# A change to a kernel

A Trainium2 kernel in raw Bass. Each change is traced through the code before it is run; then its result is given, and at the end why.

## The inputs

From the reference program:

~~~python
kernel_name = 'mk_prb_d4_jaxref_r8_1f27cb'
~~~

The reference program's inputs, by name, type and shape:

~~~text
L0_attn_hidden_states: float32 [8, 256, 128]
L0_attn_Wq: float32 [128, 128]
L0_attn_Wk: float32 [128, 128]
L0_attn_Wv: float32 [128, 128]
L0_attn_Wlr: float32 [32, 128]
L0_attn_Wg: float32 [128, 128]
L0_attn_Wo: float32 [128, 128]
L0_attn_cq: float32 [128, 4]
L0_attn_ck: float32 [128, 4]
L0_attn_cv: float32 [128, 4]
L0_attn_W_in_init: float32 [1, 4, 16, 8]
L0_attn_W_out_init: float32 [1, 4, 16, 8]
L0_attn_ln_g: float32 [8]
L0_attn_ln_b: float32 [8]
L0_ffn_ternary_weight: int32 [128, 128]
L0_ffn_bias: float32 [128]
L0_ffn_act_scale: float32 []
L1_attn_W_DQ: float32 [64, 8]
L1_attn_W_UQ: float32 [8, 64]
L1_attn_W_DKV: float32 [128, 8]
L1_attn_W_UKV: float32 [16, 128]
L1_attn_W_QR: float32 [64, 8]
L1_attn_W_KR: float32 [64, 8]
L1_attn_W_O: float32 [8, 8]
L1_attn_q_norm_w: float32 [8]
L1_attn_k_norm_w: float32 [8]
L1_ffn_gate_w: float32 [8, 128]
L1_ffn_expert_w1: float32 [8, 128, 256]
L1_ffn_expert_w2: float32 [8, 256, 128]
L1_ffn_ln_gamma: float32 [128]
L1_ffn_ln_beta: float32 [128]
L2_attn_wq: float32 [128, 128]
L2_attn_wk: float32 [128, 128]
L2_attn_wv: float32 [128, 128]
L2_attn_wo: float32 [128, 128]
L2_attn_bo: float32 [128]
L2_ffn_Wg: float32 [16, 128]
L2_ffn_bg: float32 [16]
L2_ffn_Wgu: float32 [16, 128, 256]
L2_ffn_bgu: float32 [16, 256]
L2_ffn_Wd: float32 [16, 128, 128]
L2_ffn_bd: float32 [16, 128]
L3_attn_g1: float32 [128]
L3_attn_b1: float32 [128]
L3_attn_Wa: float32 [128, 128]
L3_attn_ba: float32 [128]
L3_attn_Wb: float32 [128, 128]
L3_attn_bb: float32 [128]
L3_attn_Wc: float32 [128, 128]
L3_attn_bc: float32 [128]
L3_attn_g2: float32 [128]
L3_attn_b2: float32 [128]
L3_attn_W1: float32 [128, 512]
L3_attn_bm1: float32 [512]
L3_attn_W2: float32 [512, 128]
L3_attn_bm2: float32 [128]
L3_ffn_w_gate: float32 [352, 128]
L3_ffn_w_up: float32 [352, 128]
L3_ffn_w_down: float32 [128, 352]
~~~

## The kernel

This version passes the check below. Parts that the changes do not touch are left out, as marked.

~~~python
import math
from contextlib import ExitStack
import concourse.bass as bass
from concourse import mybir
ALU = mybir.AluOpType
ACT = mybir.ActivationFunctionType
AX = mybir.AxisListType
F32 = mybir.dt.float32
BF16 = mybir.dt.bfloat16
F32R = mybir.dt.float32r
I32 = mybir.dt.int32
B, L, D = 8, 256, 128
H = 16
HD = D // H
P = 128
NT = B * L // P
TPB = L // P
N = B * L
CH = 512
# ... lines 20 to 22 left out
def rep(ap, axis, n):
    shape = list(ap.shape)
    return ap.unsqueeze(axis).to_broadcast(shape[:axis] + [n] + shape[axis:])
# ... lines 26 to 33 left out
        self.engine, self.semaphore, self.base, self.turn, self.count = engine, semaphore, 0, 0, 0
# ... lines 35 to 39 left out
    def then(self, instruction):
        self.mark(instruction)
        self.settle()
    def enter(self, i, per_turn):
        self.base, self.count, self.turn, self.per_turn = self.base + self.count, 0, i * per_turn, per_turn
    def leave(self, turns):
        assert self.count == self.per_turn, (self.count, self.per_turn)
        self.base, self.count, self.turn = self.base + turns * self.per_turn, 0, 0
# ... lines 48 to 54 left out
        self.eye16 = self.keep("eye16", [P, P], BF16)
# ... lines 56 to 58 left out
    def sem(self, name):
        self.sems.append(self.nc.alloc_semaphore(name=name))
        return self.sems[-1]
# ... lines 62 to 105 left out
def layer_norm(core, name, src, dst, dstT, eps, gain=None, shift=None, ready=None, loads=(), zero=()):
    nc = core.nc
    with ExitStack() as local:
        def sb(n, shape, dtype=F32):
            return local.enter_context(nc.sbuf_tensor(f"{name}_{n}", shape, dtype))
# ... lines 111 to 170 left out
CK = 16
NCK = L // CK
DI = 4
# ... lines 174 to 177 left out
HH = H // 2
# ... lines 179 to 182 left out
        def sb(n, shape, dtype=F32):
            return local.enter_context(core.nc.sbuf_tensor(f"l0_{n}", shape, dtype))
        self.core, self.weights_dram = core, weights_dram
# ... lines 186 to 188 left out
        self.weights = sb("weights", [D, SLOTS, 48])
        self.taps, self.tap_last = sb("taps", [P, 3, TAPS]), sb("tap_last", [P, 3])
        self.first = sb("first", [P, 2, DI])
        self.ln_g, self.ln_b = sb("ln_g", [P, HD]), sb("ln_b", [P, HD])
        self.rows = [sb(f"rows{j}", [P, NCK, B, 2, CK]) for j in range(3)]
# ... lines 194 to 224 left out
        order.then(pool.affine_select(out=self.norm_back[:, :, :], in_=self.norm_back[:, :, :], compare_op=ALU.not_equal, fill=1.0,
                                      base=0, pattern=[[-H, B], [-1, H], [0, HD]], channel_multiplier=1))
# ... lines 227 to 231 left out
        for at in range(4):
# ... lines 233 to 235 left out
        order.then(pool.affine_select(out=self.token_sel[:, :, :, :], in_=self.token_sel[:, :, :, :], compare_op=ALU.not_equal,
                                      fill=1.0, base=0, pattern=[[-64, 2], [-1, HH], [-HH, 8]], channel_multiplier=1))
# ... lines 238 to 243 left out
        order.then(pool.affine_select(out=self.later[:, :], in_=self.later[:, :], compare_op=ALU.is_gt, fill=0.0,
                                      base=0, pattern=[[-1, P]], channel_multiplier=1))
        for sign, base in ((1, 0), (-1, CK - 1)):
# ... lines 247 to 249 left out
        for j, weights in enumerate((self.w_in, self.w_out)):
# ... lines 251 to 263 left out
def l0_project(core, fast):
    nc = core.nc
    BANKS = 4
    SETS = 8
    with ExitStack() as local:
        def sb(n, shape):
            return local.enter_context(nc.sbuf_tensor(f"l0p_{n}", shape, F32))
# ... lines 271 to 281 left out
        v_ready, silued, squared, summed = (core.sem(f"l0p_{n}") for n in ("v_ready", "silued", "squared", "summed"))
# ... lines 283 to 476 left out
def l0_scan(core, fast):
# ... lines 478 to 480 left out
    SET = 2 * STATE
    RATE_IN, RATE_OUT = 0, 1
    with ExitStack() as local:
        def sb(n, shape):
            return local.enter_context(nc.sbuf_tensor(f"l0s_{n}", shape, F32))
# ... lines 486 to 489 left out
        SETS = ("own", "out", "in")
# ... lines 491 to 510 left out
        def sem(n):
            return core.sem(f"l0s_{n}")
        drawn = sem("drawn")
        scored, down, exped, ready = ({n: sem(f"{n}_{x}") for n in SETS} for x in ("scored", "down", "exped", "ready"))
# ... lines 515 to 528 left out
        with nc.Block() as block:
            @block.tensor
            def _(pe):
# ... lines 532 to 543 left out
                def add(first, count, toks, c, shares):
                    for g in range(2):
                        for b4 in range(4):
                            rows = slice(32 * b4, 32 * b4 + 32)
                            sums = w_ps[:, b4, first * SET:(first + count) * SET].rearrange("p (w g s) -> p w g s", w=count, g=2)
# ... lines 549 to 616 left out
            def _(act):
                def exponent(n, c, part=slice(0, 2 * SET), scale=1.0):
                    act.wait_ge(down[n], c + 1)
                    nc.scalar.activation(exp_ps[n][:, part], shifted[n][:, part], ACT.Exp, scale=scale).then_inc(exped[n], 1)
# ... lines 621 to 670 left out
            def _(dve):
                order = Order(dve, dve_order)
                def lower(n, c, size, part=slice(0, 2)):
                    dve.wait_ge(scored[n], c + 1)
                    cols = slice(part.start * SET, part.stop * SET)
                    tops = top[n][:, cols.start // size:cols.stop // size]
# ... lines 677 to 690 left out
                def mask(weights, which):
                    sums = w_ps[:, :, which * SET:(which + 1) * SET].rearrange("p b (g s) -> p b g s", g=2)
                    return nc.vector.tensor_tensor(weights[:, :, :, :].rearrange("p g b s -> p b g s"), sums,
                                                   rep(rep(fast.w_mask[:, :, :].rearrange("p h i -> p (h i)"), 1, 2), 1, 4), ALU.mult)
# ... lines 695 to 728 left out
def l0_finish(core, fast, w_gate_dram, w_out_dram, ternary_dram, bias_dram, act_scale_dram):
# ... lines 730 to 734 left out
    BANKS, PER_BANK = 4, NCK // 4
    with ExitStack() as local:
        def sb(n, shape, dtype=F32):
            return local.enter_context(nc.sbuf_tensor(f"l0f_{n}", shape, dtype))
# ... lines 739 to 751 left out
        heads = ps("heads", [D, BANKS, PER_BANK, 2, 4, CK])
# ... lines 753 to 762 left out
        with nc.Block() as block:
# ... lines 764 to 813 left out
            def _(dve):
# ... lines 815 to 847 left out
                for bank in range(BANKS):
                    dve.wait_ge(spread, bank + 1)
# ... lines 850 to 860 left out
MASKED = -1e30
E1, F1 = 8, 256
G1 = E1 + 2 * D
class Route:
    PARTS = 4
    def __init__(self, core, local, stage, experts, choices, columns, drams):
        def sb(n, shape, dtype=F32):
            return local.enter_context(core.nc.sbuf_tensor(f"{stage}r_{n}", shape, dtype))
        self.core, self.experts, self.choices = core, experts, choices
        self.tiles = NT * choices + experts - 1
        self.rows_dram, self.done_dram = drams
        self.sent = [sb(f"sent{i}", [P, NT, columns]) for i in range(choices)]
        self.xn = self.sent[0][:, :, 0:D]
        self.rows = sb("rows", [P, self.tiles, columns])
        self.ranks, self.carry = sb("ranks", [P, experts]), sb("carry", [P, experts, NT])
        self.before, self.all = sb("before", [P, P]), sb("all", [P, P])
# ... lines 877 to 883 left out
        self.at, self.slot = sb("at", [P, choices, NT]), [sb(f"slot{i}", [P, NT], I32) for i in range(choices)]
# ... lines 885 to 893 left out
    def zero(self):
# ... lines 895 to 897 left out
        pool.iota(self.rows[:, :, D:D + 1].bitcast(I32), [[P, self.tiles], [1, 1]], base=N * self.choices,
                  channel_multiplier=1).then_inc(self.blank, 1)
# ... lines 900 to 911 left out
        pool.affine_select(out=self.before[:, :], in_=self.before[:, :], compare_op=ALU.is_gt, fill=0.0, base=0,
                           pattern=[[1, P]], channel_multiplier=-1).then_inc(self.drawn, 1)
# ... lines 914 to 935 left out
    def count(self, pe, earlier, totals):
        nc = self.core.nc
        pe.wait_ge(self.picked, 1)
        hits = self.any_hit[:, :, :].rearrange("p t e -> p (t e)")
        nc.tensor.matmul(earlier, self.before[:, :], hits, start=True, stop=True)
        nc.tensor.matmul(totals, self.all[:, :], hits, start=True, stop=True).then_inc(self.counted, 1)
# ... lines 942 to 957 left out
    def place(self, order, earlier):
# ... lines 959 to 961 left out
        for i in range(self.choices):
            order.then(nc.vector.tensor_tensor(self.over[:, 0:NT, :], self.spare[:, :, :], self.hit[i][:, :, :], ALU.mult))
            order.then(nc.vector.tensor_reduce(self.at[:, i, :], self.over[:, 0:NT, :], AX.X, ALU.add))
            nc.vector.tensor_copy(self.slot[i][:, :], self.at[:, i, :]).then_inc(self.placed, 1)
# ... lines 966 to 971 left out
    def spread_rows(self, i, tiles):
        pool = self.core.nc.gpsimd
        pool.wait_ge(self.placed, i + 1)
        pool.wait_ge(self.blanked, 16)
        for t in tiles:
            pool.indirect_dma_start(self.rows_dram, bass.IndirectOffsetOnAxis(ap=self.slot[i][:, t:t + 1], axis=0),
                                    self.sent[i][:, t, :], None).then_inc(self.spread, 16)
    def fetch_rows(self, sp):
        sp.wait_ge(self.spread, 16 * NT * self.choices)
        rows = self.rows_dram.rearrange("(t p) d -> p t d", p=P)
# ... lines 982 to 997 left out
class Latent:
    def __init__(self, core, local):
        def sb(n, shape, dtype=F32):
            return local.enter_context(core.nc.sbuf_tensor(f"l1_{n}", shape, dtype))
# ... lines 1002 to 1009 left out
        self.causal = sb("causal", [P, 4, P], BF16)
    def stage_values(self, core, b, i, staged):
        for t in range(TPB):
            v = self.va[:, bass.ds(b * TPB + t, 1), 0:D].rearrange("p o (h d) -> p (o h) d", d=HD)
            core.nc.gpsimd.tensor_copy(self.v_of[i][:, t, :, 0:HD], v).then_inc(staged, 1)
    def rows_of(self, b):
        return self.qkT[:, :, bass.ds(b * L, L)]
def l1_project(core, lat, loads, wo, router):
    nc = core.nc
    with ExitStack() as local:
        def sb(n, shape, dtype=F32):
            return local.enter_context(nc.sbuf_tensor(f"l1p_{n}", shape, dtype))
# ... lines 1022 to 1034 left out
        first = [ps(f"first{i}", [P, G1]) for i in range(2)]
        second = [ps(f"second{i}", [P, 2 * D]) for i in range(2)]
# ... lines 1037 to 1042 left out
        squared, summed, rooted = core.sem("l1p_squared"), core.sem("l1p_summed"), core.sem("l1p_rooted")
# ... lines 1044 to 1050 left out
        with nc.Block() as block:
# ... lines 1052 to 1058 left out
            def _(pool):
# ... lines 1060 to 1063 left out
                order.then(nc.gpsimd.affine_select(out=quad_of[:, :, :], in_=quad_of[:, :, :], compare_op=ALU.is_ge, fill=0.0,
                                                   base=0, pattern=[[128, 4], [-32, H]], channel_multiplier=1))
                order.mark(nc.gpsimd.affine_select(out=quad_of[:, :, :], in_=quad_of[:, :, :], compare_op=ALU.is_ge, fill=0.0,
                                                   base=31, pattern=[[-128, 4], [32, H]], channel_multiplier=-1))
                sums = lat.w_ctx[:, :, D:D + H]
                order.settle()
                nc.gpsimd.affine_select(out=sums, in_=sums, compare_op=ALU.not_equal, fill=1.0,
                                        base=-HD, pattern=[[128, 4], [-32, H]], channel_multiplier=1).then_inc(masks, 1)
                order.then(nc.gpsimd.memset(set_out[:, :, :, :, :, :, :].rearrange("p a b g j c d -> p (a b g j c d)"), 0.0))
                for which, copies in enumerate((((0, 1), (2, 3)), ((0, 2), (1, 3)))):
                    for half in range(2):
                        for copy in copies[half]:
                            part = set_out[:, which, half, :, :, copy, :]
                            last = nc.gpsimd.affine_select(out=part, in_=part, compare_op=ALU.not_equal, fill=1.0, base=0,
                                                           pattern=[[-4 * HD, 4], [-HD, 4], [-1, HD]], channel_multiplier=1)
                            order.mark(last) if (which, copy) != (1, 3) else last.then_inc(maps_drawn, 1)
                order.then(nc.gpsimd.memset(lat.causal[:, :, :], 0.0))
                order.mark(nc.gpsimd.affine_select(out=lat.causal[:, :, :], in_=lat.causal[:, :, :], compare_op=ALU.is_ge,
                                                   fill=MASKED, base=0, pattern=[[0, 4], [-1, P]], channel_multiplier=1))
# ... lines 1083 to 1087 left out
                for c in range(NC):
# ... lines 1089 to 1092 left out
                    nc.gpsimd.tensor_tensor(k, k, lat.va[:, rows, D:2 * D], ALU.add).then_inc(k_ready, 1)
                    if c == 0:
                        lat.stage_values(core, 0, 0, first_staged)
                    if c == 1:
                        pool.wait_ge(first_high, 1)
                        rest(nc.gpsimd, lat.low[0][:, :, :], lat.rows_of(0), lat.high[0][:, :, :]).then_inc(first_staged, 1)
            @block.tensor
            def _(pe):
# ... lines 1101 to 1107 left out
                def turn(at):
                    which, chunk = TURNS[at]
                    pe.wait_ge((q_ready, k_ready)[which], chunk + 1)
                    if at >= 2:
                        pe.wait_ge(turned_taken, at - 1)
# ... lines 1113 to 1116 left out
                for t in range(NT):
# ... lines 1118 to 1120 left out
                    nc.tensor.matmul(first[t % 2][:, :], tile, wide[:, 0:G1], start=True, stop=True).then_inc(first_made, 1)
                    if t >= 2:
                        pe.wait_ge(second_taken, t - 1)
                    nc.tensor.matmul(second[t % 2][:, :], tile, wide[:, G1:G1 + 2 * D], start=True, stop=True).then_inc(second_made, 1)
# ... lines 1125 to 1127 left out
            def _(act):
                def take(at):
                    which, chunk = TURNS[at]
                    act.wait_ge(turned_made, at + 1)
                    nc.scalar.copy(lat.qkT[:, which, chunk * CH:(chunk + 1) * CH], turned[at % 2][:, :]).then_inc(turned_taken, 1)
                    if TURNS[at] == (1, 0):
                        act.wait_ge(turned_taken, at + 1)
                        nc.scalar.activation(lat.high[0][:, :, :], lat.rows_of(0), ACT.Identity).then_inc(first_high, 1)
                def root(c):
                    rows = slice(c * TPC, (c + 1) * TPC)
                    act.wait_ge(summed, c + 1)
                    nc.scalar.activation(rms[:, rows, :], rms[:, rows, :], ACT.Sqrt, bias=eps_col[:, :], scale=1.0 / HD).then_inc(rooted, 1)
                for t in range(NT):
                    act.wait_ge(first_made, t + 1)
                    nc.scalar.copy(lat.qk[:, t, :], first[t % 2][:, :]).then_inc(first_taken, 1)
                    if t % TPC == TPC - 1:
                        rows = slice(t - TPC + 1, t + 1)
                        act.wait_ge(first_taken, t + 1)
                        nc.scalar.activation(square[:, rows, :], lat.qk[:, rows, 0:2 * D], ACT.Square).then_inc(squared, 1)
# ... lines 1147 to 1157 left out
            def _(dve):
# ... lines 1159 to 1164 left out
                for m, at in enumerate(starts):
                    block_diagonal = wide[:, at:at + D].rearrange("p (h d) -> p h d", d=HD)
# ... lines 1167 to 1169 left out
                for g in range(4):
                    order.mark(nc.vector.tensor_tensor(lat.w_ctx[:, g, 0:D].rearrange("p (h o) -> p h o", o=HD),
# ... lines 1172 to 1175 left out
                def scale(c):
# ... lines 1177 to 1179 left out
                    for j in range(c * TPC, (c + 1) * TPC):
                        qk = lat.qk[:, j, 0:2 * D].rearrange("p (h d) -> p h d", d=HD)
# ... lines 1182 to 1184 left out
                    q = lat.qk[:, rows, 0:D]
                    nc.vector.tensor_tensor(q, q, rep(gain[:, 0:D], 1, TPC), ALU.mult).then_inc(q_ready, 1)
                for t in range(NT):
                    dve.wait_ge(second_made, t + 1)
                    nc.vector.tensor_copy(lat.va[:, t, :], second[t % 2][:, :]).then_inc(second_taken, 1)
                    if t % TPC == TPC - 1:
# ... lines 1191 to 1193 left out
                        nc.vector.tensor_reduce(rms[:, rows, :], square[:, rows, :].rearrange("p t (h d) -> p t h d", d=HD),
                                                AX.X, ALU.add).then_inc(summed, 1)
# ... lines 1196 to 1202 left out
def l1_attention(core, lat, route, experts):
    nc = core.nc
    GROUPS = 4 * B
    AHEAD = 5
    RING = 3
    WIDE = 3 * P
    with ExitStack() as local:
        def sb(n, shape, dtype=F32):
            return local.enter_context(nc.sbuf_tensor(f"l1a_{n}", shape, dtype))
        def ps(n, shape):
            return local.enter_context(nc.psum_tensor(f"l1a_{n}", shape, F32))
        v_of, causal = lat.v_of, lat.causal
        q_rows, k_rows = ([sb(f"{n}{i}", [P, 4, L], F32R) for i in range(RING)] for n in ("q_rows", "k_rows"))
        weights = [sb(f"weights{i}", [P, 2, WIDE]) for i in range(4)]
        tops = [sb(f"tops{i}", [P, H, 3]) for i in range(2)]
# ... lines 1218 to 1223 stand in the diff
        ctx_ps, side = ps("ctx_ps", [P, CH]), ps("side", [P, CH])
        earlier, totals = ctx_ps[:, L:L + NT * E1], ctx_ps[:, L + NT * E1:L + 2 * NT * E1]
        out_ps = side[:, 0:TPB * (D + H)].rearrange("p (t d) -> p t d", t=TPB)
        halved, low_ready, v_staged = core.sem("l1a_halved"), core.sem("l1a_low_ready"), core.sem("l1a_v_staged")
        rows_made, rows_taken = core.sem("l1a_rows_made"), core.sem("l1a_rows_taken")
        picks_drawn, picks_ready, wide_zeroed = core.sem("l1a_picks_drawn"), core.sem("l1a_picks_ready"), core.sem("l1a_wide_zeroed")
# ... lines 1230 to 1241 stand in the diff
                experts.load_affine(sp)
                sp.wait_ge(route.tiled, 1)
                for j in range(Experts.HELD):
                    experts.load(sp, route, j)
                route.fetch_rows(sp)
            @block.gpsimd
            def _(pool):
                order = Order(pool, pool_order)
                def take_rest(b):
                    pool.wait_ge(halved, b)
                    rest(nc.gpsimd, lat.low[b % 2][:, :, :], lat.rows_of(b), lat.high[b % 2][:, :, :]).then_inc(low_ready, 1)
                nc.gpsimd.memset(top_wide[:, :, :, :].bitcast(F32), 0.0).then_inc(wide_zeroed, 1)
                order.then(nc.gpsimd.memset(pick_rows[:, :], 0.0))
                take_rest(1)
                for j in range(4):
                    for at in (0, 4):
                        order.then(nc.gpsimd.affine_select(out=pick_rows[:, :], in_=pick_rows[:, :], compare_op=ALU.not_equal, fill=1.0,
# ... lines 1259 to 1271 stand in the diff
                    which = r // 2
                    if b and r == 0:
                        pe.wait_ge(low_ready, b)
                    for n in range(2):
                        g = r % 2 * 2 + n
                        nc.tensor.matmul(bank[:, n * L:(n + 1) * L], lat.set_out[:, which, 0, g, :], lat.high[b % 2][:, which, :],
                                         start=True, stop=False)
                        last = nc.tensor.matmul(bank[:, n * L:(n + 1) * L], lat.set_out[:, which, 1, g, :], lat.low[b % 2][:, which, :],
                                                start=False, stop=True)
                    last.then_inc(rows_made, 1)
# ... lines 1282 to 1300 stand in the diff
                    if k:
                        pe.wait_ge(exped, 2 * k + s - 1)
                    if g == 0 and s == 0:
                        pe.wait_ge(tops_kept, b + 1)
                    def second(a):
                        rows = row_tile(2 * s + a)
                        nc.tensor.matmul(by_key[:, 2 * s + a, 0:P], kk[rows, g, P:L], q[rows, g, P:L], start=True, stop=False, skip_group_check=True)
                    def first(a):
                        rows = row_tile(2 * s + a)
# ... lines 1310 to 1338 stand in the diff
                            key_second(a)
# ... lines 1340 to 1352 stand in the diff
                        pe.wait_ge(ctx_taken, k)
                    if b and g == 0:
                        pe.wait_ge(v_staged, 2 * b)
                    for t in range(TPB):
                        for j in range(4):
                            w = weights[(2 * k + j // 2) % 4][:, j % 2, :]
                            last = nc.tensor.matmul(ctx_ps[row_tile(j), t * P:L], v_of[b % 2][:, t, 4 * g + j, :],
                                                    w[:, P:WIDE] if t == 0 else w[:, 0:P], start=t == 0, stop=t == TPB - 1, skip_group_check=True)
                    last.then_inc(summed, 1)
                def turn_tops(b):
                    pe.wait_ge(tops_low, b + 1)
                    for n, tile in enumerate((1, 0, 1)):
                        last = nc.tensor.transpose(side[:, n * P:(n + 1) * P], top_wide[:, tile, :, :].rearrange("p j c -> p (j c)").bitcast(F32),
                                                   core.eye[:, :])
                    last.then_inc(tops_turned, 1)
                def project(b):
# ... lines 1369 to 1371 left out
                    for tile in range(TPB):
                        for g in range(4):
                            last = nc.tensor.matmul(out_ps[:, tile, :], ctx_sb[b % 2][:, g, tile * P:(tile + 1) * P],
                                                    lat.w_ctx[:, g, :], start=g == 0, stop=g == 3)
# ... lines 1376 to 1393 stand in the diff
                for k in range(GROUPS):
# ... lines 1395 to 1402 stand in the diff
                                pe.wait_ge(rows_taken, k + 9)
                            else:
                                pe.wait_ge(rows_taken, GROUPS)
                            if b:
                                pe.wait_ge(out_taken, b)
                            turn_tops(b + 1)
                    elif later < B:
                        if g == 0:
                            pe.wait_ge(tops_kept, b + 1)
                        pe.wait_ge(rows_taken, k + 9)
                        if g == 2 and b:
# ... lines 1414 to 1419 stand in the diff
                        project(b - 1)
                    if g == 3 and later < B:
                        pe.wait_ge(tops_kept, b + 2)
                        set_rows_out(later, r, side)
                sums(GROUPS - 1)
                project(B - 1)
            @block.scalar
            def _(act):
                def take_rows(b, r, bank):
                    act.wait_ge(rows_made, 4 * b + r + 1)
                    groups = slice(r % 2 * 2, r % 2 * 2 + 2)
                    out = (q_rows, k_rows)[r // 2][b % RING][:, groups, :].rearrange("p g l -> p (g l)")
                    nc.scalar.activation(out, bank[:, :], ACT.Identity).then_inc(rows_taken, 1)
                def halve(b):
                    if b >= 2:
                        act.wait_ge(rows_made, 4 * (b - 1))
                    nc.scalar.activation(lat.high[b % 2][:, :, :], lat.rows_of(b), ACT.Identity).then_inc(halved, 1)
                def exponent(k, s):
                    at = 2 * k + s
                    act.wait_ge(key_made, at + 1)
                    if at >= 4:
                        act.wait_ge(summed, (at - 4) // 2 + 1)
                    nc.scalar.activation(weights[at % 4][:, :, :], by_key[:, 2 * s:2 * s + 2, 0:WIDE], ACT.Exp).then_inc(exped, 1)
                def round_tops(b):
# ... lines 1444 to 1446 left out
                    for tile in range(TPB):
                        last = nc.scalar.activation(top_wide[:, tile, :, 0:4], tops[b % 2][:, :, 2 - tile].rearrange("p (g j) -> p j g", j=4),
                                                    ACT.Identity, scale=-1.0)
                    last.then_inc(tops_high, 1)
                def take_ctx(k):
                    b, g = divmod(k, 4)
                    act.wait_ge(summed, k + 1)
                    nc.scalar.copy(ctx_sb[b % 2][:, g, :], ctx_ps[:, 0:L]).then_inc(ctx_taken, 1)
                halve(1)
                for r in range(4):
                    take_rows(0, r, by_key[:, r, :])
                halve(2)
# ... lines 1459 to 1465 stand in the diff
                    b, g = divmod(k, 4)
                    later, r = rounds_of(k)
                    exponent(k, 0)
                    if g == 3:
                        if b + 1 < B:
                            round_tops(b + 1)
                    elif later < B:
# ... lines 1473 to 1481 stand in the diff
            @block.vector
            def _(dve):
                order = Order(dve, dve_order)
                def find_tops(k, s):
# ... lines 1486 to 1492 stand in the diff
                    dve.wait_ge(topped, 8 * (b + 1))
                    nc.vector.tensor_tensor(top[:, :, 1], top[:, :, 0], top[:, :, 1], ALU.max).then_inc(tops_ready, 1)
                    dve.wait_ge(tops_high, b + 1)
# ... lines 1496 to 1499 left out
                def keep_tops(b):
                    dve.wait_ge(tops_turned, b + 1)
                    nc.vector.tensor_copy(topT[b % 2][:, :], side[:, 0:WIDE]).then_inc(tops_kept, 1)
                def finish(b):
# ... lines 1504 to 1508 left out
                                                       rep(rsum[:, tile, :], 2, HD), ALU.mult)
                        order.mark(last) if tile == 0 else last.then_inc(out_taken, 1)
                    dve.wait_ge(out_taken, b + 1)
# ... lines 1512 to 1517 stand in the diff
                    find_tops(k, 1)
                join_tops(0)
                find_tops(4, 0)
                find_tops(4, 1)
                keep_tops(0)
                for k in range(GROUPS):
                    b, g = divmod(k, 4)
                    if g == 3 and b + 1 < B:
                        join_tops(b + 1)
# ... lines 1527 to 1532 stand in the diff
                        route.start_tiles(order, totals)
                        route.place(order, earlier)
                    if k == 1:
# ... lines 1536 to 1541 stand in the diff
    def __init__(self, core, local, tiles, w1_dram, w2_dram, gamma_dram, beta_dram):
        def sb(n, shape):
            return local.enter_context(core.nc.sbuf_tensor(f"l1e_{n}", shape, F32))
        self.drams = w1_dram, w2_dram, gamma_dram, beta_dram
# ... lines 1546 to 1553 left out
    def load(self, sp, route, j):
        w1_dram, w2_dram = self.drams[:2]
        at, arrived = j % self.HELD, self.w_in if j < self.HELD else self.later_in[j - self.HELD]
        e = bass.ds(sp.value_load(route.expert[0:1, j:j + 1], min_val=0, max_val=E1 - 1), 1)
        sp.dma_start(self.w1[:, at, :], w1_dram[e].rearrange("o d f -> d (o f)")).then_inc(arrived, 16)
        sp.dma_start(self.w2[:, at, :, :], w2_dram[e].rearrange("o (k p) d -> p (o k) d", p=P)).then_inc(arrived, 16)
    def wait(self, pe, j):
        if j == 0:
            pe.wait_ge(self.w_in, 32 * self.HELD)
        elif j >= self.HELD:
            pe.wait_ge(self.later_in[j - self.HELD], 32)
def l1_experts(core, lat, route, experts):
    nc = core.nc
    HALVES = F1 // P
    T, HELD = route.tiles, Experts.HELD
    with ExitStack() as local:
        def sb(n, shape, dtype=F32):
            return local.enter_context(nc.sbuf_tensor(f"l1e_{n}", shape, dtype))
# ... lines 1572 to 1584 left out
        shifted, exped = core.sem("l1e_shifted"), core.sem("l1e_exped")
# ... lines 1586 to 1593 left out
        with nc.Block() as block:
# ... lines 1595 to 1647 left out
            def _(act):
                act.wait_ge(shifted, 1)
                nc.scalar.activation(expd[:, :, :], expd[:, :, :], ACT.Exp).then_inc(exped, 1)
# ... lines 1651 to 1664 left out
            def _(dve):
# ... lines 1666 to 1668 left out
                def take_rows(j):
                    dve.wait_ge(turned_made, j + 1)
                    if j >= 3:
                        dve.wait_ge(upped, j - 2)
                    nc.vector.tensor_copy(rowsT[j % 3][:, :], turned[j % 2][:, 0:P]).then_inc(turned_taken, 1)
                take_rows(0)
                take_rows(1)
                dve.wait_ge(exped, 1)
# ... lines 1677 to 1707 left out
                for part in near:
                    count = part.stop - part.start
# ... lines 1710 to 1721 left out
        def sb(n, shape, dtype=F32):
            return local.enter_context(core.nc.sbuf_tensor(f"l2_{n}", shape, dtype))
# ... lines 1724 to 1727 left out
class Gated:
    HELD = 20
    def __init__(self, core, local, tiles, wgu_dram, wd_dram):
        def sb(n, shape, dtype=F32):
            return local.enter_context(core.nc.sbuf_tensor(f"l2e_{n}", shape, dtype))
# ... lines 1733 to 1739 left out
    def load(self, sp, route, j):
        wgu_dram, wd_dram = self.drams
        at, arrived = j % self.HELD, self.w_in if j < self.HELD else self.later_in[j - self.HELD]
        e = bass.ds(sp.value_load(route.expert[0:1, j:j + 1], min_val=0, max_val=E2 - 1), 1)
        sp.dma_start(self.wgu[:, at, :], wgu_dram[e].rearrange("o d f -> d (o f)")).then_inc(arrived, 16)
        sp.dma_start(self.wd[:, at, :], wd_dram[e].rearrange("o f d -> f (o d)")).then_inc(arrived, 16)
# ... lines 1746 to 1754 left out
def l2_attention(core, lin, loads, route, gated):
# ... lines 1756 to 1758 left out
    EARLY = 9
    with ExitStack() as local:
        def sb(n, shape, dtype=F32):
            return local.enter_context(nc.sbuf_tensor(f"l2a_{n}", shape, dtype))
# ... lines 1763 to 1772 left out
        q_made, q_cut, q_exped, q_done = (core.sem(f"l2a_q_{n}") for n in ("made", "cut", "exped", "done"))
        t_made, t_cut, t_exped, t_done = (core.sem(f"l2a_t_{n}") for n in ("made", "cut", "exped", "done"))
        v_taken, summed = core.sem("l2a_v_taken"), core.sem("l2a_summed")
        with ExitStack() as first_half, nc.Block() as block:
            work = [first_half.enter_context(nc.psum_tensor(f"l2a_work{i}", [P, TPB, CH], F32)) for i in range(2)]
            s_ps = first_half.enter_context(nc.psum_tensor("l2a_s", [D, B // 2, 2, L], F32))
            logits_ps = work[1][:, 1, 0:NT * E2]
            earlier, totals = s_ps[:, B // 2 - 1, 0, :], s_ps[:, B // 2 - 1, 1, :]
# ... lines 1781 to 1786 left out
            def _(pool):
                nc.gpsimd.iota(gated.index[:, :], [[1, 1]], base=0, channel_multiplier=1).then_inc(indexed, 1)
# ... lines 1789 to 1795 left out
            def _(pe):
# ... lines 1797 to 1808 left out
                def sums(b):
                    pe.wait_ge(t_done, b + 1)
                    if b == B - 2:
                        pe.wait_ge(route.placed, 2)
                    for t in range(TPB):
                        last = nc.tensor.matmul(s_ps[:, b // 2, b % 2, 0:D + 1], k[:, b * TPB + t, :], v[:, b * TPB + t, :],
                                                start=t == 0, stop=t == TPB - 1)
                    last.then_inc(summed, 1)
# ... lines 1817 to 1830 left out
            def _(act):
                for c in range(NC):
                    rows = slice(c * TPC, (c + 1) * TPC)
                    nc.scalar.copy(route.sent[1][:, rows, 0:D], route.sent[0][:, rows, 0:D]).then_inc(xn_copied, 1)
# ... lines 1835 to 1844 left out
            def _(dve):
# ... lines 1846 to 1854 left out
                def give_shares():
# ... lines 1856 to 1860 left out
                    for i in range(2):
                        nc.vector.tensor_scalar_mul(route.sent[i][:, :, D + 1], share[i][:, :], 1.0 / ALPHA).then_inc(shared, 1)
# ... lines 1863 to 1902 left out
                for b in range(B):
                    dve.wait_ge(summed, 2 * (b // 2 + 1))
# ... lines 1905 to 1911 left out
        with ExitStack() as second_half, nc.Block() as block:
# ... lines 1913 to 1917 left out
            side = [ps(f"side{i}", [P, CH]) for i in range(2)]
# ... lines 1919 to 1937 left out
            def _(pe):
# ... lines 1939 to 1962 left out
                nc.tensor.transpose(side[1][0:2 * E2, 0:F2], bgu[:, :, :].rearrange("p e j -> p (e j)"), core.eye[:, :]).then_inc(bias_turned, 1)
# ... lines 1964 to 2022 left out
def l2_experts(core, route, gated):
    nc = core.nc
    TOP = ALPHA * CLAMP / (1.0 + math.exp(-ALPHA * CLAMP))
    T, HELD = route.tiles, Gated.HELD
    with ExitStack() as local:
        def sb(n, shape, dtype=F32):
            return local.enter_context(nc.sbuf_tensor(f"l2e_{n}", shape, dtype))
# ... lines 2030 to 2040 left out
        with nc.Block() as block:
# ... lines 2042 to 2097 left out
            def _(dve):
                order = Order(dve, dve_order)
                def take_rows(j):
                    dve.wait_ge(turned_made, j + 1)
                    if j >= 3:
                        dve.wait_ge(up_made, j - 2)
                    nc.vector.tensor_copy(rowsT[j % 3][:, :], turned[j % 2][:, 0:P]).then_inc(turned_taken, 1)
# ... lines 2105 to 2145 left out
        def sb(n, shape, dtype=F32):
            return local.enter_context(nc.sbuf_tensor(f"l3r_{n}", shape, dtype))
# ... lines 2148 to 2199 left out
def l3_mlp(core, hT, y, loads, four):
    nc = core.nc
    with ExitStack() as local:
        def sb(n, shape, dtype=F32):
            return local.enter_context(nc.sbuf_tensor(f"l3m_{n}", shape, dtype))
# ... lines 2205 to 2207 left out
        down = [local.enter_context(nc.psum_tensor(f"l3m_down{i}", [P, TPC, D], F32)) for i in range(2)]
# ... lines 2209 to 2261 left out
    order.then(nc.vector.tensor_reduce(scale, source, AX.X, ALU.max, apply_absolute_value=True))
# ... lines 2263 to 2265 left out
def fp4_levels(nc, order, source, inv, level, grain, last=True):
# ... lines 2267 to 2272 left out
class Four:
    def __init__(self, core, local, w_gate_dram, w_up_dram, w_down_dram):
        def sb(n, shape, dtype=F32):
            return local.enter_context(core.nc.sbuf_tensor(f"l3q_{n}", shape, dtype))
        self.core, self.drams = core, (w_gate_dram, w_up_dram, w_down_dram)
# ... lines 2278 to 2280 left out
        self.weights = sb("weights", [P, WB, BLK])
        self.wlevel, self.wgrain = sb("wlevel", [P, WB, BLK]), sb("wgrain", [P, WB, BLK])
        self.wscale, self.winv = sb("wscale", [P, WB]), sb("winv", [P, WB])
        self.rows = [self.weights[:, i * KT3 * XB:(i + 1) * KT3 * XB, :] for i in range(2)]
        self.down_rows = self.weights[:, 2 * KT3 * XB:, :]
        (self.loaded, self.zeroed, self.order, self.ready, self.turned, self.taken) = (
            core.sem(f"l3q_{n}") for n in ("loaded", "zeroed", "order", "ready", "turned", "taken"))
# ... lines 2288 to 2296 left out
    def round(self, dve):
        nc, order = self.core.nc, Order(dve, self.order)
        dve.wait_ge(self.loaded, 16 * 7)
        weights, level = self.weights[:, :, :], self.wlevel[:, :, :]
# ... lines 2301 to 2309 left out
        for bank, part in zip(banks, self.rows):
# ... lines 2311 to 2326 left out
def l3_fp4(core, four, out_dram):
    nc = core.nc
    gate_upT, downT, xlevel, xscale = four.gate_upT, four.downT, four.xlevel, four.xscale
    with ExitStack() as local:
        def sb(n, shape, dtype=F32):
            return local.enter_context(nc.sbuf_tensor(f"l3t_{n}", shape, dtype))
# ... lines 2333 to 2343 left out
        with ExitStack() as second_half, nc.Block() as block:
# ... lines 2345 to 2378 left out
            def _(pe):
# ... lines 2380 to 2392 left out
                def back(b, i):
# ... lines 2394 to 2472 left out
            for n, shape in (("rows", (tiles * P, columns)), ("done", (choices * N + tiles * P, D)))]
def build(nc, io, out_dram):
    with ExitStack() as stack:
        core = Core(nc, stack)
# ... lines 2477 to 2565 left out
~~~

## The check

Each version is built for the chip and then run in the instruction-level simulator with its race detector on. The run must end, and the outputs must be finite and agree with the reference within bounds. A version can fail by a data race, a semaphore race, a deadlock, NaN or inf, wrong values, a read of memory that it has not written, or a refusal by the build. The simulator fills memory that was never written with NaN and refuses most reads of bytes that still belong to an earlier tile. The race detector takes semaphore waits and drains, with what follows from them, as order. Queue order serves between TensorE's matmuls and transposes, except in the row-tile case below; on another engine it does not order a compute instruction's write after an earlier compute instruction's read, whatever the distance. It also counts as data races, when nothing orders them, two engines on one PSUM bank and 32-partition quadrant, reads included; two matmuls from different row tiles of one tiling mode into one bank and quadrant; and two Pool instructions in which different Q7 cores both read or both write the same 16 partitions, the cores being counted from each operand's start partition. A wait on an engine's compute instruction covers its earlier compute instructions. Most reads of SBUF or PSUM bytes last written under another tensor's name are refused, padding included.

## Change 1, to the kernel above

~~~diff
--- before.py
+++ after.py
@@ -1218,6 +1218,7 @@
         top_wide = sb("top_wide", [P, TPB, 4, 32], F32R)
         topT = [sb(f"topT{i}", [P, WIDE], F32R) for i in range(2)]
         pick_rows, pick_top = sb("pick_rows", [P, 4]), sb("pick_top", [P, 4, P], F32R)
+        cap = sb("cap", [P, P])
         ctx_sb = [sb(f"ctx{i}", [P, 4, L]) for i in range(2)]
         rsum, part = sb("rsum", [P, TPB, H]), sb("part", [P, TPB, D])
         by_query, by_key = ps("by_query", [P, 2, CH]), ps("by_key", [P, 4, CH])
@@ -1230,12 +1231,19 @@
         query_made, topped, key_made, exped = (core.sem(f"l1a_{n}") for n in ("query_made", "topped", "key_made", "exped"))
         tops_ready, tops_high, tops_low = (core.sem(f"l1a_{n}") for n in ("tops_ready", "tops_high", "tops_low"))
         tops_turned, tops_kept = core.sem("l1a_tops_turned"), core.sem("l1a_tops_kept")
+        cap_drawn, selected, capped = (core.sem(f"l1a_{n}") for n in ("cap_drawn", "selected", "capped"))
         summed, ctx_taken, out_made, out_taken = (core.sem(f"l1a_{n}") for n in ("summed", "ctx_taken", "out_made", "out_taken"))
         dve_order, pool_order = core.sem("l1a_dve_order"), core.sem("l1a_pool_order")
         def rounds_of(k):
             return divmod(k + 2 * 4 + 1, 4)
         def row_tile(j):
             return slice(32 * j, 32 * j + 32)
+        pairs = (by_query[:, :, :], by_key[:, 0:2, :], by_key[:, 2:4, :])
+        EARLY = 2 * AHEAD
+        def pair_of(unit):
+            return pairs[unit % 3] if unit < EARLY else pairs[0]
+        def own_keys(at):
+            return weights[at % 4][:, :, 0:L].rearrange("p a (t q) -> p a t q", q=P)
         with nc.Block() as block:
             @block.sync
             def _(sp):
@@ -1259,13 +1267,25 @@
                                                            base=-32 * j - at, pattern=[[-1, 4]], channel_multiplier=1))
                 pool.nop().then_inc(picks_drawn, 1)
                 take_rest(2)
+                nc.gpsimd.memset(cap[:, :], 3.0e38)
+                nc.gpsimd.affine_select(out=cap[:, :], in_=cap[:, :], compare_op=ALU.is_ge, fill=0.0, base=0, pattern=[[1, P]],
+                                        channel_multiplier=-1).then_inc(cap_drawn, 1)
                 lat.stage_values(core, 1, 1, v_staged)
-                for b in range(2, B):
-                    if b + 1 < B:
-                        take_rest(b + 1)
-                    pool.wait_ge(summed, 4 * (b - 1))
-                    lat.stage_values(core, b, b % 2, v_staged)
-                    route.spread_rows(0, range((b - 2) * NT // (B - 2), (b - 1) * NT // (B - 2)))
+                sent = 0
+                for k in range(GROUPS):
+                    b, g = divmod(k, 4)
+                    at = 2 * k
+                    pool.wait_ge(exped, at + 1)
+                    nc.gpsimd.affine_select(out=own_keys(at), in_=own_keys(at), compare_op=ALU.is_ge, fill=0.0, base=0,
+                                            pattern=[[0, 2], [0, TPB], [1, P]], channel_multiplier=-1).then_inc(selected, 1)
+                    if g == 2 and (k + 10) // 4 < B:
+                        take_rest((k + 10) // 4)
+                    elif k >= 4 and sent < NT:
+                        route.spread_rows(0, range(sent, sent + 1))
+                        sent += 1
+                    if g == 1 and 1 <= b and b + 1 < B:
+                        pool.wait_ge(summed, 4 * b)
+                        lat.stage_values(core, b + 1, (b + 1) % 2, v_staged)
             @block.tensor
             def _(pe):
                 def set_rows_out(b, r, bank):
@@ -1282,19 +1302,23 @@
                 def of_queries(k, s):
                     b, g = divmod(k, 4)
                     q, kk = q_rows[b % RING], k_rows[b % RING]
-                    pe.wait_ge(topped, 2 * k + s)
+                    unit = 2 * k + s
+                    bank = pair_of(unit)
+                    back = 3 if unit < EARLY else 1
+                    if unit >= back:
+                        pe.wait_ge(topped, unit - back + 1)
                     if g == 0 and s == 0:
                         pe.wait_ge(rows_taken, 4 * (b + 1))
+                    def mask(a):
+                        nc.tensor.matmul(bank[:, a, P:WIDE], core.eye16[:, :], causal[:, 0:2, :], start=True, stop=False,
+                                         skip_group_check=True)
                     def second(a):
                         rows = row_tile(2 * (1 - s) + a)
-                        nc.tensor.matmul(by_query[:, a, 0:L], q[rows, g, P:L], kk[rows, g, :], start=True, stop=False, skip_group_check=True)
+                        nc.tensor.matmul(bank[:, a, 0:L], q[rows, g, P:L], kk[rows, g, :], start=False, stop=False, skip_group_check=True)
                     def first(a):
                         rows = row_tile(2 * (1 - s) + a)
-                        nc.tensor.matmul(by_query[:, a, L:WIDE], q[rows, g, 0:P], kk[rows, g, 0:P], start=False, stop=False, skip_group_check=True)
-                    def mask(a):
-                        return nc.tensor.matmul(by_query[:, a, P:WIDE], core.eye16[:, :], causal[:, 0:2, :], start=False, stop=True,
-                                                skip_group_check=True)
-                    return second, first, mask
+                        return nc.tensor.matmul(bank[:, a, L:WIDE], q[rows, g, 0:P], kk[rows, g, 0:P], start=False, stop=True, skip_group_check=True)
+                    return mask, second, first
                 def of_keys(k, s):
                     b, g = divmod(k, 4)
                     q, kk = q_rows[b % RING], k_rows[b % RING]
@@ -1310,29 +1334,27 @@
                         nc.tensor.matmul(by_key[:, 2 * s + a, P:WIDE], kk[rows, g, 0:P], q[rows, g, :], start=False, stop=False, skip_group_check=True)
                     def lower(a):
                         rows = row_tile(2 * s + a)
-                        nc.tensor.matmul(by_key[:, 2 * s + a, 0:WIDE], pick_top[rows, g, :], topT[b % 2][rows, :], start=False, stop=False,
-                                         skip_group_check=True)
-                    def mask(a):
-                        return nc.tensor.matmul(by_key[:, 2 * s + a, 0:L], causal[:, 0, :], rep(core.eye16[:, :], 1, 2), start=False, stop=True,
+                        return nc.tensor.matmul(by_key[:, 2 * s + a, 0:WIDE], pick_top[rows, g, :], topT[b % 2][rows, :], start=False, stop=True,
                                                 skip_group_check=True)
-                    return second, first, lower, mask
+                    return second, first, lower
                 def only_queries(k, s):
                     for write in of_queries(k, s):
                         for a in range(2):
                             last = write(a)
                     last.then_inc(query_made, 1)
                 def step(k, s):
-                    key_second, key_first, key_lower, key_mask = of_keys(k, s)
                     if k + AHEAD < GROUPS:
-                        query_second, query_first, query_mask = of_queries(k + AHEAD, s)
+                        query_mask, query_second, query_first = of_queries(k + AHEAD, s)
+                        for a in range(2):
+                            query_mask(a)
+                    key_second, key_first, key_lower = of_keys(k, s)
+                    if k + AHEAD < GROUPS:
                         for a in range(2):
                             key_second(a)
                             query_second(a)
                         for a in range(2):
                             key_first(a)
-                            query_first(a)
-                        for a in range(2):
-                            last = query_mask(a)
+                            last = query_first(a)
                         last.then_inc(query_made, 1)
                     else:
                         for a in range(2):
@@ -1340,13 +1362,12 @@
                         for a in range(2):
                             key_first(a)
                     for a in range(2):
-                        key_lower(a)
-                    for a in range(2):
-                        last = key_mask(a)
+                        last = key_lower(a)
                     last.then_inc(key_made, 1)
                 def sums(k):
                     b, g = divmod(k, 4)
-                    pe.wait_ge(exped, 2 * k + 2)
+                    pe.wait_ge(selected, k + 1)
+                    pe.wait_ge(capped, k + 1)
                     if k == 0:
                         pe.wait_ge(route.placed, 1)
                     else:
@@ -1376,18 +1397,13 @@
                     last.then_inc(out_made, 1)
                 for r in range(4):
                     set_rows_out(0, r, by_key[:, r, :])
-                only_queries(0, 0)
-                only_queries(0, 1)
-                for r in range(4):
-                    pe.wait_ge(rows_taken, r + 1)
-                    set_rows_out(1, r, by_key[:, r, :])
-                route.count(pe, earlier, totals)
-                for k in range(1, 4):
-                    for s in range(2):
-                        only_queries(k, s)
-                set_rows_out(2, 0, side)
-                for s in range(2):
-                    only_queries(4, s)
+                for unit in range(EARLY):
+                    only_queries(unit // 2, unit % 2)
+                    if unit == 2:
+                        route.count(pe, earlier, totals)
+                    if 3 <= unit < 8:
+                        pe.wait_ge(rows_taken, unit + 1)
+                        set_rows_out(1 + (unit - 3) // 4, (unit - 3) % 4, side)
                 pe.wait_ge(rows_taken, 9)
                 turn_tops(0)
                 pe.wait_ge(picks_ready, 1)
@@ -1395,8 +1411,6 @@
                     b, g = divmod(k, 4)
                     later, r = rounds_of(k)
                     step(k, 0)
-                    if k:
-                        sums(k - 1)
                     if g == 3:
                         if b + 1 < B:
                             if later < B + 1 and k + 8 < GROUPS:
@@ -1414,6 +1428,8 @@
                             pe.wait_ge(out_taken, b)
                         set_rows_out(later, r, side)
                     step(k, 1)
+                    if k:
+                        sums(k - 1)
                     if g == 1 and b:
                         pe.wait_ge(rows_taken, min(k + 10, GROUPS))
                         pe.wait_ge(tops_kept, b + 1)
@@ -1459,7 +1475,7 @@
                 act.wait_ge(picks_drawn, 1)
                 nc.scalar.activation(pick_top[:, :, :], rep(pick_rows[:, :], 2, P), ACT.Identity).then_inc(picks_ready, 1)
                 for r in range(4):
-                    take_rows(1, r, by_key[:, r, :])
+                    take_rows(1, r, side)
                 take_rows(2, 0, side)
                 round_tops(0)
                 for k in range(GROUPS):
@@ -1473,9 +1489,9 @@
                         take_rows(later, r, side)
                     if g == 2 and (k + 10) // 4 < B:
                         halve((k + 10) // 4)
+                    exponent(k, 1)
                     if k:
                         take_ctx(k - 1)
-                    exponent(k, 1)
                     if g == 3 and later < B:
                         take_rows(later, r, side)
                 take_ctx(GROUPS - 1)
@@ -1486,7 +1502,7 @@
                     b, g = divmod(k, 4)
                     heads = slice(4 * g + 2 * (1 - s), 4 * g + 2 * (1 - s) + 2)
                     dve.wait_ge(query_made, 2 * k + s + 1)
-                    nc.vector.tensor_reduce(tops[b % 2][:, heads, :], by_query[:, :, 0:WIDE].rearrange("p a (r k) -> p a r k", k=P),
+                    nc.vector.tensor_reduce(tops[b % 2][:, heads, :], pair_of(2 * k + s)[:, :, 0:WIDE].rearrange("p a (r k) -> p a r k", k=P),
                                             AX.X, ALU.max).then_inc(topped, 1)
                 def join_tops(b):
                     top = tops[b % 2]
@@ -1512,6 +1528,12 @@
                     order.settle()
                     rows = core.x[:, b * TPB:(b + 1) * TPB, :]
                     nc.vector.tensor_tensor(rows, rows, part[:, :, :], ALU.add)
+                def cap_late(k):
+                    at = 2 * k + 1
+                    if k == 0:
+                        dve.wait_ge(cap_drawn, 1)
+                    dve.wait_ge(exped, at + 1)
+                    nc.vector.tensor_tensor(own_keys(at), own_keys(at), rep(rep(cap[:, :], 1, TPB), 1, 2), ALU.min).then_inc(capped, 1)
                 route.pick(order, lat.qk[:, :, 2 * D:2 * D + E1])
                 for k in range(4):
                     find_tops(k, 0)
@@ -1527,6 +1549,8 @@
                     for s in range(2):
                         if k + AHEAD < GROUPS:
                             find_tops(k + AHEAD, s)
+                        if s == 0 and k:
+                            cap_late(k - 1)
                         if g == 3 and s == 0 and b + 1 < B:
                             keep_tops(b + 1)
                     if k == 0:
@@ -1536,6 +1560,7 @@
                         route.name_tiles(order)
                     if g == 1 and b:
                         finish(b - 1)
+                cap_late(GROUPS - 1)
                 finish(B - 1)
 class Experts:
     HELD = 10
~~~

### Trace

1. Hunks in order.
 - New SBUF tile `cap` [P, P] F32, 512 bytes per partition.
 - New semaphores `cap_drawn`, `selected`, `capped`; helpers `pairs`, `EARLY` = 10, `pair_of`, `own_keys`.
 - Pool: draws `cap`, then makes one in-place `affine_select` on `weights` per k, with `take_rest`, `spread_rows` and `stage_values` spread over k.
 - PE `of_queries`: bank rotation, mask first. `of_keys`: mask removed. `step`: reordered. `sums`: waits on `selected` and `capped`.
 - PE prologue: ten units rotate over three bank pairs, row sets go to `side`; `sums(k - 1)` moves after `step(k, 1)`.
 - ACT: `take_rows(1, r, side)`, and `take_ctx` moves after `exponent(k, 1)`.
 - DVE: `find_tops` reads `pair_of`, and `cap_late` is new.

2. Bank rotation. Unit 0 uses `by_query`, unit 1 `by_key[0:2]`, unit 2 `by_key[2:4]`, unit 3 `by_query` again. Could unit 1 hit `by_key` while ACT still takes rows 0? Unit 0 waits `rows_taken` >= 4, and PE is in order. Unit 3 waits `topped` >= 1, unit 9 waits `topped` >= 7. Unit 10 has back = 1 and waits `topped` >= 10, which covers the reads of units 7 and 8 in `by_key` before the first key matmul in `step(0, 0)`. That closes.

3. Accumulation bits. `mask(a)` starts on columns 128 to 383, clearing the bank's bits and setting its own. `second(a)` on 0 to 255 then overwrites 0 to 127 and adds on 128 to 255; `first(a)` adds on 256 to 383. The Trainium skill's PSUM page gives exactly this rule. The banks of a = 0 and a = 1 differ, so the 32-row tiles 2(1-s)+a do not share a bank within a unit. The mask is a full-array matmul, not a row tile of the same mode.

4. Prologue through `side`. Units 3 to 7 wait `rows_taken` >= 4 to 8 and write (1,0), (1,1), (1,2), (1,3), (2,0). ACT takes them in that order, giving 9 in all. Unit 8 needs `rows_taken` >= 8, reached before (2,0) is taken. `low_ready` 1 and 2 come from `take_rest(1)` and `take_rest(2)`, issued before the Pool loop; `halve(2)` follows the takes of batch 0. No cycle appears. `route.count` after unit 2 waits `picked`, and `route.pick` precedes all `find_tops`.

5. Main loop waits. k = 1: `step(1, 0)`, `step(1, 1)`, then `sums(0)` waits `selected` >= 1 and `capped` >= 1. Pool raises the first after `exped` >= 1, DVE the second in k = 1 after `find_tops(6, 0)`, needing `exped` >= 2. ACT has issued both exponents of k = 0.
 Middle, k = 10: `exponent(10, 0)` has at = 20 and waits `summed` >= 9, supplied by `sums(8)` after `step(9, 1)`. ACT `take_ctx(9)` waits `summed` >= 10 after `exponent(10, 1)`, while PE reaches `sums(9)` after `step(10, 1)`. `sums(9)` waits `ctx_taken` >= 9, given by `take_ctx(8)` in ACT's k = 9.
 Last: PE `sums(31)` needs `selected` 32 and `capped` 32, the latter from `cap_late(GROUPS - 1)`. Acyclic on the printed lines.

6. Pool duties. `stage_values(b + 1)` at k = 4b+1 waits `summed` >= 4b, supplied by `sums(4b - 1)` in PE's iteration 4b; no later select is needed for it. `take_rest(3)` at k = 2 follows ACT's `halve(3)` after `exponent(2, 0)`. From k = 4 to 31 there are 28 trips, four (6, 10, 14, 18) taken by `take_rest`, so the 16 spreads all go out. Counts agree.

7. Mask meaning. `own_keys` covers columns 0:L as two 128 blocks, the ones the removed `key_mask` covered. The condition q - key >= 0 keeps, and 0 otherwise. `cap` holds 3.0e38 where q >= key and 0 below, so `min` leaves valid weights alone and sends an overflowed weight to 0. Even units go to Pool, odd to DVE, and weights slots 2k and 2k+1 are disjoint. ACT's overwrite of a slot waits `summed`, and `sums` waited on both masks. Whether an unmasked exponent overflows depends on data.

8. Drawing `cap`. The lines are
 `nc.gpsimd.memset(cap[:, :], 3.0e38)`
 `nc.gpsimd.affine_select(out=cap[:, :], in_=cap[:, :], ...).then_inc(cap_drawn, 1)`.
 What orders the memset's write before the select's read and rewrite of the same 512 bytes? The memset has no `then_inc`, no `order.mark` or `order.then`, and no Pool wait or drain lies between the two. `take_rest(2)` lies before both, so its wait cannot help. The memset of `pick_rows` a few lines above is wrapped in `order.then`, as is that of `lat.causal`.
 Is it harmless because each Q7 core keeps to its own partitions? The core-split rule is an additional race condition, not a source of order. The check takes only semaphore waits and drains, with what follows from them, as order between compute instructions outside TensorE. The read-after-write and write-after-write on `cap` are therefore unordered on every schedule.

9. Does a later wait repair it? `cap_late(0)` waits `cap_drawn`, which covers earlier Pool instructions for DVE's read, but it comes after the memset/select pair and orders nothing inside it. The finding stands.

10. Other places. All new operands of Pool are SBUF, and the select pattern [[0, 2], [0, TPB], [1, P]] matches the 2 x 2 x 128 view. DVE's `min` has one shape on both inputs, all starting at partition 0. 512 added bytes is small growth. Nothing here points to a build refusal.

11. Weighing. The bank rotation, the accumulation order and the wait chains close. The one fault is the unordered memset and in-place select on `cap`, present on every schedule and met early in the attention block, before any output. The forecast is a data race between the two Pool instructions on `cap`.

Verdict before the run: it fails with a data race (chance of passing: 5 in 100).

### Result

The version failed with a data race.

~~~text
RaceCondition: Single-core race (core 0)
READ(l1a_cap) without proper synchronization with prior op WRITE(l1a_cap) which is Pool instruction #243, but this READ is only synchronized with Pool instructions through #241.
Prior Instruction I-4958 :  PL Memset out=[dt.float32@l1a_cap_set:[[128, 128], [1, 128]]] mode=Const constant=2137108966 
Current Instruction I-4959 :  PL TensorScalarAffineSelect out=[dt.float32@l1a_cap_set:[[128, 128], [1, 128]]] in=[R[Pool_zero], dt.float32@l1a_cap_set:[[128, 128], [1, 128]]] base=0 pattern=[[1, 128]] channel_multiplier=-1 compare_op=AluOpType.is_ge fill_value=nan  update:S[l1a_cap_drawn]++1
~~~

## Trying a fix

Step 8 found this fault. The prior instruction I-4958, Pool #243, is the bare `memset` of `cap`; I-4959 is the in-place `affine_select`, synchronised only through Pool #241. The repair must make Pool wait for the `memset`, which `order.then` supplies where it is issued.

~~~diff
--- before.py
+++ after.py
@@ -1268,5 +1268,5 @@
                 pool.nop().then_inc(picks_drawn, 1)
                 take_rest(2)
-                nc.gpsimd.memset(cap[:, :], 3.0e38)
+                order.then(nc.gpsimd.memset(cap[:, :], 3.0e38))
                 nc.gpsimd.affine_select(out=cap[:, :], in_=cap[:, :], compare_op=ALU.is_ge, fill=0.0, base=0, pattern=[[1, P]],
                                         channel_multiplier=-1).then_inc(cap_drawn, 1)
~~~

The `memset` now raises `pool_order` and Pool waits for it before the `affine_select` reads and rewrites `cap`; `cap_drawn` still orders DVE's read. The added count stays in an `Order` used outside any device loop, and no space is added. The weight masks follow `exped`, and `sums` waits for both. What remains is a second fault in the bank rotation or an overflowing unmasked exponent, each less likely than a pass. Chance of passing: 82 in 100.

The patched version passed the check.

The run confirms that the ordered `memset` clears the report and that nothing else fails in the simulator; the patched version was not run on a chip. The patch cures the fault, keeps the whole change and adds only a wait between the two draws of `cap`. The forecast's "raises `pool_order` and Pool waits" rests on left-out lines of `mark` and `settle`, so it is likely rather than shown. The printed lines show no other place to mend.

## Why change 1 failed

The deciding rule is the check's: outside TensorE, order between compute instructions comes from semaphore waits and drains, with what follows from them, so a Pool compute instruction that reads what the previous one wrote needs a wait or a drain between them. Before the change there was no `cap` to protect; the draw of `pick_rows` nearby already went through `order.then`.

Chip effect, not run: both operands start at partition 0, so each Q7 core would read only partitions it wrote itself. The Trainium skill's GPSIMD page warns of stale reads for partitions written by a different core, and says completion means the data has landed, not merely been pushed. Whether a core's own pushed writes are visible to its next instruction is left open here, so harm is unclear.

The trace in hindsight. The forecast of the trace was right, by the real cause. Step 8 decided it, and step 9 rightly refused `cap_drawn` as a cure. Recounted: unit 9 waits `topped` >= 7; `exponent(10, 0)` waits `summed` >= 9; from k = 4 there are 28 trips less four (6, 10, 14, 18), leaving 24 for 16 spreads. The pass of the patched version supports, for the simulator, the bank rotation, accumulation bits and wait chains of steps 2 to 6, and the values of step 7 on the test's inputs.

To carry over. When an instruction on an engine other than TensorE reads or rewrites what an earlier one on the same engine wrote, as an in-place `affine_select` does after a memset, check for a semaphore wait or a drain that orders the two; a wait on the second one's increment orders only what follows that wait.
